# A change to a kernel

A Trainium2 kernel in raw Bass. Each change is traced through the code before it is run; then its result is given, and at the end why.

## The inputs

From the reference program:

~~~python
kernel_name = 'mk_seq_preln_d1_jaxref_r8_2855b1'
~~~

The reference program's inputs, by name, type and shape:

~~~text
L0_attn_x: float32 [1, 2048, 128]
L0_attn_Wq: float32 [128, 128]
L0_attn_Wk: float32 [128, 128]
L0_attn_Wv: float32 [128, 128]
L0_attn_Wo: float32 [128, 128]
L0_ffn_wqkv: float32 [2, 128, 1536]
L0_ffn_q_scale: float32 [2, 64]
L0_ffn_k_scale: float32 [2, 64]
L0_ffn_wo: float32 [2, 512, 128]
L0_ffn_ln_g: float32 [2, 128]
L0_ffn_ln_b: float32 [2, 128]
L0_ffn_w1: float32 [2, 128, 682]
L0_ffn_b1: float32 [2, 682]
L0_ffn_w2: float32 [2, 341, 128]
L0_ffn_b2: float32 [2, 128]
~~~

## The kernel

This version passes the check below. Parts that the changes do not touch are left out, as marked.

~~~python
from contextlib import ExitStack
import numpy as np
import concourse.bass as bass
from concourse import mybir
F32 = mybir.dt.float32
BF16 = mybir.dt.bfloat16
ALU = mybir.AluOpType
ACT = mybir.ActivationFunctionType
X_AXIS = mybir.AxisListType.X
P = 128
S = 2048
D = 128
T = S // P
BLK = 512
NB = S // BLK
TPB = BLK // P
H = 16
DH = D // H
PAIRS = H // 2
GROUPS = H // 4
HALF = 64
SPLIT = 6 * DH
# ... lines 23 to 29 stand in the diff
WIN = 64
INNER = LH * LD
HID = 341
HCH = (128, 128, 85)
LAYERS = 2
KEYS = WIN + P
def max_units(q, g):
    return [(t, pair, c, par) for t in range(TPB * q, TPB * (q + 1)) for pair in (2 * g, 2 * g + 1)
            for c in range(t // TPB + 1) for par in range(2)]
def share(units, i, n):
    return units[len(units) * i // n:len(units) * (i + 1) // n]
def build(nc, a, out):
    with ExitStack() as ctx:
        def sb(name, shape, dt=F32):
            return ctx.enter_context(nc.sbuf_tensor(name, shape, dt))
        keep = {
            "ps": ctx.enter_context(nc.psum_tensor("ps", [P, 8, BLK], F32)),
            "x": sb("x_rows", [P, T, D]),
            "ident": sb("ident", [P, P]),
            "identb": sb("identb", [P, P], BF16),
            "half": sb("minus_half", [P, 16]),
# ... lines 51 to 58 left out
def first_attention(nc, ctx, a, keep):
    def sb(name, shape, dt=F32):
        return ctx.enter_context(nc.sbuf_tensor(name, shape, dt))
    def sem(name):
        return ctx.enter_context(nc.semaphore(name))
    ps, x, ident, identb = keep["ps"], keep["x"], keep["ident"], keep["identb"]
    half, mv, rstd, stat = keep["half"], keep["mv"], keep["rstd"], keep["stat"]
# ... lines 66 to 72 left out
    wo = sb("wo_t", [P, D])
# ... lines 74 to 80 left out
    part = sb("split_part", [P, 2, 2, 3, BLK], BF16)
# ... lines 82 to 87 left out
    rden = sb("rden", [P, 2, H])
    on = sb("o_norm", [P, 2, D])
# ... lines 90 to 95 left out
    s_proj, s_v, s_vc = sem("projected"), sem("v_projected"), sem("v_copied")
# ... lines 97 to 99 left out
    s_ones, s_zero = sem("ones_rows"), sem("stacks_zeroed")
# ... lines 101 to 224 left out
            def turn(b):
                if b >= 2:
                    pe.wait_ge(s_xtc, b - 1)
                for j in range(TPB):
                    t = TPB * b + j
                    pe.wait_ge(s_xn, t + 1)
                    pe.transpose(ps[:, b % 2, j * P:(j + 1) * P], xn[:, t, :], ident[:, :]).then_inc(s_xt, 1)
# ... lines 232 to 251 left out
    OB, SM, RING = 4, 5, 3
    scale = float(DH) ** -0.5
# ... lines 254 to 256 left out
    s_st, s_e, s_av, s_oc = sem("scores"), sem("exps"), sem("values"), sem("out_copied")
# ... lines 258 to 307 left out
            def values(k, kt):
                q, g = CHUNKS[k]
                n = step_at[k] + kt
                off = max(0, kt - TPB * q) * P
                pe.wait_ge(s_e, 2 * n + 2)
                if kt == 0 and k >= 1:
                    pe.wait_ge(s_oc, k)
                for j in range(4):
                    mm = pe.matmul(ps[VW * j:VW * (j + 1), OB, off:BLK], v[:, kt, 4 * g + j, :],
                                   probs[:, n % 2, j // 2, j % 2, 0:BLK - off],
                                   start=kt == 0, stop=kt == TPB * (q + 1) - 1)
                mm.then_inc(s_av, 1)
# ... lines 320 to 341 left out
        def _(act):
            for k, (q, g) in enumerate(CHUNKS):
                for kt in range(n_steps(k)):
                    off = max(0, kt - TPB * q) * P
                    for pr in range(2):
                        n = 2 * (step_at[k] + kt) + pr
                        act.wait_ge(s_st, n + 1)
                        if n >= 4:
                            act.wait_ge(s_av, n // 2 - 1)
                        act.activation(probs[:, n // 2 % 2, pr, :, 0:BLK - off],
                                       ps[:, 2 * (n % 2):2 * (n % 2) + 2, 0:BLK - off], ACT.Exp,
                                       scale=scale).then_inc(s_e, 1)
# ... lines 354 to 368 left out
            def copy_out(k):
                q, g = CHUNKS[k]
                dve.wait_ge(s_av, step_at[k] + n_steps(k))
                dve.tensor_copy(outT[:, g, q * BLK:(q + 1) * BLK], ps[:, OB, :]).then_inc(s_oc, 1)
# ... lines 373 to 391 left out
        def _(sp):
            for k, (q, g) in enumerate(CHUNKS):
                sp.wait_ge(s_smr, turn_slot[k] + 1)
                for w in range(2):
                    for par in range(2):
                        at = HALF * par + SPLIT + w
                        sp.dma_start(qs[at:at + 1, q, 2 * g:2 * g + 2, :],
                                     mrow[2 * par:2 * par + 2, w, :]).then_inc(s_mrow[k % 2], 16)
            for k in (NC - 2, NC - 1):
                sp.wait_ge(s_mrow[k % 2], 64 * (k // 2 + 1))
    s_pick, s_rd, s_on, s_ont, s_ontc, s_y, s_yadd = (sem(n) for n in (
        "picked", "rden_done", "o_normed", "o_turned", "o_turned_copied", "o_projected", "o_added"))
    with nc.Block() as block:
        @block.tensor
        def _(pe):
            def gather(t):
                if t >= 2:
                    pe.wait_ge(s_on, t - 1)
                for g in range(GROUPS):
                    mm = pe.matmul(ps[:, t % 2, 36 * g:36 * (g + 1)], outT[:, g, t * P:(t + 1) * P], pick[:, :],
                                   start=True, stop=True)
                mm.then_inc(s_pick, 1)
            def turn(t):
                pe.wait_ge(s_on, t + 1)
                if t >= 2:
                    pe.wait_ge(s_ontc, t - 1)
                pe.transpose(ps[:, 2 + t % 2, 0:P], on[:, t % 2, :], ident[:, :]).then_inc(s_ont, 1)
            def project(t):
                pe.wait_ge(s_ontc, t + 1)
                if t >= 2:
                    pe.wait_ge(s_yadd, t - 1)
                pe.matmul(ps[:, 4 + t % 2, 0:D], onT[:, (t % 2) * P:(t % 2) * P + P], wo[:, :],
                          start=True, stop=True).then_inc(s_y, 1)
# ... lines 425 to 432 left out
        def _(dve):
            def norm(t):
                dve.wait_ge(s_pick, t + 1)
                got = ps[:, t % 2, 0:H * 9].rearrange("p (h d) -> p h d", d=9)
                dve.reciprocal(rden[:, t % 2, :], got[:, :, DH]).then_inc(s_rd, 1)
# ... lines 438 to 440 left out
                dve.tensor_tensor(on[:, t % 2, :].rearrange("p (h d) -> p h d", d=DH), got[:, :, 0:DH],
                                  rden[:, t % 2, :].unsqueeze(2).to_broadcast([P, H, DH]), ALU.mult).then_inc(s_on, 1)
            def add(t):
                dve.wait_ge(s_y, t + 1)
                dve.tensor_tensor(x[:, t, :], x[:, t, :], ps[:, 4 + t % 2, 0:D], ALU.add).then_inc(s_yadd, 1)
# ... lines 446 to 451 left out
        def _(act):
            for t in range(T):
                act.wait_ge(s_ont, t + 1)
                if t >= 2:
                    act.wait_ge(s_y, t - 1)
                act.activation(onT[:, (t % 2) * P:(t % 2) * P + P], ps[:, 2 + t % 2, 0:P],
                               ACT.Copy).then_inc(s_ontc, 1)
def layers(nc, ctx, a, keep, out):
    def sb(name, shape, dt=F32):
        return ctx.enter_context(nc.sbuf_tensor(name, shape, dt))
    def sem(name):
        return ctx.enter_context(nc.semaphore(name))
    w = {
        "xs": sb("xs", [P, T, D]),
        "xa": sb("xa", [P, T, D]),
        "hT": sb("h_t", [P, WIN + S]),
        "wqkv": sb("wqkv", [P, LAYERS, 3 * INNER]),
        "wo": sb("wo_l", [P, LAYERS, INNER // P, D]),
        "w1": sb("w1", [P, LAYERS, 2 * HID]),
        "w2": sb("w2", [P, LAYERS, len(HCH), D]),
        "gb": sb("ln_gb", [P, LAYERS, 2]),
        "b1": sb("b1", [P, LAYERS, 2, len(HCH)]),
        "b2": sb("b2", [1, LAYERS, D]),
# ... lines 475 to 481 stand in the diff
        "work": sb("work", [P, 7 * 1024]),
    }
    xs, tab, qks = w["xs"], w["tab"], w["qks"]
    x, mv, rstd, stat, half = keep["x"], keep["mv"], keep["rstd"], keep["stat"], keep["half"]
    s_lw, s_tab, s_zero, s_scaled = sem("layer_weights"), sem("tables_in"), sem("pads_zeroed"), sem("tables_scaled")
    s_dve, s_stat, s_pool, s_rstd, s_xs = (sem(n) for n in (
        "l_dve_chain", "l_stats", "l_pool_chain", "l_rstd", "l_xs"))
    with nc.Block() as block:
        @block.sync
        def _(sp):
            for i, n in enumerate(("q_scale", "k_scale")):
                sp.dma_start(qks[:, :, i, :], a[n].unsqueeze(0).to_broadcast([P, LAYERS, LD])).then_inc(s_tab, 16)
            for i in range(2):
                sp.dma_start(tab[:, i, :, :, :], a["xpos"][i]).then_inc(s_tab, 16)
            for dst, src in (
# ... lines 497 to 500 left out
                (w["b2"][:, :, :], a["b2"].unsqueeze(0)),
                (w["onesr"][:, :], a["ones_row"]),
                (w["gb"][:, :, :], a["ln_gb"]),
                (w["b1"][:, :, :, :], a["b1"]),
            ):
                sp.dma_start(dst, src).then_inc(s_lw, 16)
            for layer in range(LAYERS):
                sp.dma_start(w["wo"][:, layer, :, :], a["lwo"][layer].rearrange("(c p) n -> p c n", p=P)).then_inc(s_lw, 16)
                for c, rows in enumerate(HCH):
                    at = c * P
                    sp.dma_start(w["w2"][0:rows, layer, c, :], a["w2"][layer, at:at + rows, :]).then_inc(s_lw, 16)
            sp.wait_ge(s_lw, 16 * (8 + LAYERS * (1 + len(HCH))))
# ... lines 513 to 519 stand in the diff
                scale_table(pool, w, 0, i).then_inc(s_scaled, 1)
                if i == 0:
                    pool.wait_ge(s_stat, 1)
# ... lines 523 to 529 stand in the diff
            count = [0]
            def link(ins):
                count[0] += 1
                ins.then_inc(s_dve, 1)
                dve.wait_ge(s_dve, count[0])
            for t in range(T):
                link(dve.bn_stats(stat[:, t % 2, :], x[:, t, :]))
                ins = dve.bn_aggr(mv[:, t, :], stat[:, t % 2, :])
                if t == T - 1:
                    ins.then_inc(s_stat, 1)
                else:
                    link(ins)
            dve.wait_ge(s_rstd, 1)
            for t in range(T):
                dve.tensor_scalar(xs[:, t, :], x[:, t, :], mv[:, t, 0:1], rstd[:, t:t + 1],
                                  ALU.subtract, ALU.mult).then_inc(s_xs, 1)
# ... lines 546 to 770 stand in the diff
                    cols = slice(n * (LD + 1), (n + 1) * (LD + 1))
                    pe.matmul(ps[:, OB, cols], pa[:, u % 2, n, :], v[:, t, 2 * n + par, :],
                              start=True, stop=False, skip_group_check=True)
                    mm = pe.matmul(ps[WIN:P, OB, cols], pb[:, u % 2, n, :], v[0:WIN, t + 1, 2 * n + par, :],
                                   start=False, stop=True, skip_group_check=True)
# ... lines 776 to 813 stand in the diff
            def divide(u):
                t, par = divmod(u, 2)
                dve.wait_ge(s_av, u + 1)
                got = ps[:, OB, 0:HH * (LD + 1)].rearrange("p (h d) -> p h d", d=LD + 1)
                dve.reciprocal(rden[:, u % 2, :], got[:, :, LD]).then_inc(s_rd, 1)
                dve.wait_ge(s_rd, u + 1)
                if t >= 2:
                    dve.wait_ge(s_ot, t - 1)
# ... lines 822 to 857 stand in the diff
    ps, ident, half, x, rstd, mv = (keep[n] for n in ("ps", "ident", "half", "x", "rstd", "mv"))
    xs, xa, shift = w["xs"], w["xa"], w["shift"]
    stat = ctx.enter_context(nc.sbuf_tensor(f"stat_{layer}", [P, 2, 2, 6], F32))
    work = w["work"]
    hn = work[:, 0:TPB * D].rearrange("p (t c) -> p t c", t=TPB)
    hnT = work[:, 512:512 + 2 * BLK].rearrange("p (b s) -> p b s", b=2)
    gate = work[:, 1536:1536 + 2 * BLK].rearrange("p (b s) -> p b s", b=2)
    hid = work[:, 2560:2560 + 2 * 3 * BLK].rearrange("p (b c s) -> p b c s", b=2, c=3)
    SH, HB, YB = 4, 5, 6
    last = layer == LAYERS - 1
    C = len(HCH)
# ... lines 869 to 875 stand in the diff
            def shift_tokens(t):
                if t >= 1:
                    pe.wait_ge(s_hn, 2 * t)
                pe.matmul(ps[:, SH, 0:D // 2], shift[:, 0, :], xa[:, t, D // 2:D], start=True, stop=t == 0)
                if t >= 1:
                    pe.matmul(ps[:, SH, 0:D // 2], shift[:, 1, :], xa[:, t - 1, D // 2:D], start=False, stop=True
                              ).then_inc(s_sh, 1)
                else:
                    pe.matmul(ps[:, SH, 0:D // 2], shift[:, 0, :], xa[:, t, D // 2:D], start=True, stop=True
                              ).then_inc(s_sh, 1)
            def turn(t):
                pe.wait_ge(s_hn, 2 * t + 2)
                b = t // TPB
                if t % TPB == 0 and b >= 1:
                    pe.wait_ge(s_htc, b)
                mm = pe.transpose(ps[:, HB, t % TPB * P:(t % TPB + 1) * P], hn[:, t % TPB, :], ident[:, :])
                if t % TPB == TPB - 1:
                    mm.then_inc(s_ht, 1)
            def hidden(b, c):
                n = C * b + c
                rows = HCH[c]
# ... lines 897 to 899 left out
                for i in range(2):
                    at = i * HID + c * P
                    mm = pe.matmul(ps[0:rows, 2 * (n % 2) + i, :], w["w1"][:, layer, at:at + rows], hnT[:, b % 2, :],
                                   start=True, stop=True)
                mm.then_inc(s_ag, 1)
            def down(t):
# ... lines 906 to 911 left out
                for c, rows in enumerate(HCH):
                    mm = pe.matmul(dst, hid[0:rows, b % 2, c, t % TPB * P:(t % TPB + 1) * P],
                                   w["w2"][0:rows, layer, c, :], start=False, stop=c == C - 1)
                mm.then_inc(s_y, 1)
# ... lines 916 to 927 left out
        def _(dve):
            def stats(t):
                dve.bn_stats(stat[:, t % 2, 0, :], xa[:, t, 0:D // 2]).then_inc(s_st, 1)
# ... lines 931 to 937 left out
                dve.tensor_scalar(hn[:, t % TPB, 0:D // 2], xa[:, t, 0:D // 2], mv[:, t, 0:1], rstd[:, t:t + 1],
                                  ALU.subtract, ALU.mult).then_inc(s_hn, 1)
                dve.tensor_scalar(hn[:, t % TPB, D // 2:D], ps[:, SH, 0:D // 2], mv[:, t, 0:1], rstd[:, t:t + 1],
                                  ALU.subtract, ALU.mult).then_inc(s_hn, 1)
            def product(b, c):
                n = C * b + c
                rows = HCH[c]
                dve.wait_ge(s_gate, n + 1)
                if b >= 2:
                    dve.wait_ge(s_y, TPB * (b - 1))
                dve.scalar_tensor_tensor(out=hid[0:rows, b % 2, c, :], in0=ps[0:rows, 2 * (n % 2), :],
                                         scalar=w["b1"][0:rows, layer, 0, c:c + 1], in1=gate[0:rows, n % 2, :],
                                         op0=ALU.add, op1=ALU.mult).then_inc(s_hid, 1)
            def add(t):
                dve.wait_ge(s_y, t + 1)
                dve.tensor_tensor(xs[:, t, :], xa[:, t, :], ps[:, YB + t % 2, 0:D], ALU.add).then_inc(s_x, 1)
# ... lines 954 to 964 left out
        def _(pool):
            for t in range(T):
                pool.wait_ge(s_mv, t + 1)
                pool.tensor_scalar(mv[:, t, 1:2], mv[:, t, 1:2], 1e-5, None, ALU.add).then_inc(s_eps, 1)
                pool.wait_ge(s_eps, t + 1)
                pool.tensor_tensor(rstd[:, t:t + 1], mv[:, t, 1:2], half[:, 0:1], ALU.pow).then_inc(s_rs, 1)
            if last:
                for t in range(T):
                    pool.wait_ge(s_x, t + 1)
                    pool.tensor_tensor(x[:, t, :], x[:, t, :], xs[:, t, :], ALU.add).then_inc(s_eps, 1)
        @block.scalar
        def _(act):
            for b in range(NB):
# ... lines 978 to 980 left out
                act.activation(hnT[:, b % 2, :], ps[:, HB, :], ACT.Identity, bias=w["gb"][:, layer, 1:2],
                               scale=w["gb"][:, layer, 0:1]).then_inc(s_htc, 1)
                for c, rows in enumerate(HCH):
                    n = C * b + c
                    act.wait_ge(s_ag, n + 1)
                    if n >= 2:
                        act.wait_ge(s_hid, n - 1)
                    act.activation(gate[0:rows, n % 2, :], ps[0:rows, 2 * (n % 2) + 1, :], ACT.Gelu,
                                   bias=w["b1"][0:rows, layer, 1, c:c + 1]).then_inc(s_gate, 1)
        if last:
            @block.sync
            def _(sp):
# ... lines 993 to 1001 stand in the diff
    c["ident"] = np.eye(P, dtype=f32)
    c["identb"] = np.eye(P, dtype=bf16)
    ahead = np.where(np.arange(P)[None, :] > np.arange(P)[:, None], NEG, 0.0)
    c["mask_q"] = ahead.astype(bf16)
    c["mask_k"] = np.ascontiguousarray(ahead.T).astype(bf16)
    c["ones"] = np.ones((2, PAIRS * S), bf16)
    pick = np.zeros((P, 4 * 9), f32)
    for j in range(4):
        for d in range(9):
# ... lines 1011 to 1016 left out
    rows = np.arange(P) // PAIRS % DH
# ... lines 1018 to 1024 left out
    both = [np.concatenate([m, m], axis=1) for m in (np.cos(ang), np.sin(ang), grow)]
    sign = np.where(np.arange(LD) < LD // 2, 1.0, -1.0)
    tabs = []
    for m in (both[0], both[1] * sign):
        qk = np.stack([m * both[2], m / both[2]], axis=1)
# ... lines 1030 to 1037 left out
def kernel(L0_attn_x, L0_attn_Wq, L0_attn_Wk, L0_attn_Wv, L0_attn_Wo, L0_ffn_wqkv, L0_ffn_q_scale, L0_ffn_k_scale,
# ... lines 1039 to 1043 left out
    turned = order // DH * DH + (order % DH + DH // 2) % DH
# ... lines 1045 to 1053 left out
    for c, rows in enumerate(HCH):
# ... lines 1055 to 1066 left out
~~~

## The check

Each version is built for the chip and then run in the instruction-level simulator with its race detector on. The run must end, and the outputs must be finite and agree with the reference within bounds. A version can fail by a data race, a semaphore race, a deadlock, NaN or inf, wrong values, a read of memory that it has not written, or a refusal by the build. The simulator fills memory that was never written with NaN and refuses most reads of bytes that still belong to an earlier tile. The race detector takes semaphore waits and drains, with what follows from them, as order. Queue order serves between TensorE's matmuls and transposes, except in the row-tile case below; on another engine it does not order a compute instruction's write after an earlier compute instruction's read, whatever the distance. It also counts as data races, when nothing orders them, two engines on one PSUM bank and 32-partition quadrant, reads included; two matmuls from different row tiles of one tiling mode into one bank and quadrant; and two Pool instructions in which different Q7 cores both read or both write the same 16 partitions, the cores being counted from each operand's start partition. A wait on an engine's compute instruction covers its earlier compute instructions. Most reads of SBUF or PSUM bytes last written under another tensor's name are refused, padding included.

## Change 1, to the kernel above

~~~diff
--- before.py
+++ after.py
@@ -23,7 +23,7 @@
 SROWS = SPLIT + 2
 VW = 32
 NEG = -1e30
-CHUNKS = [(q, g) for q in range(NB) for g in range(GROUPS)]
+CHUNKS = [(q, g) for q in (1, 2, 3, 0) for g in range(GROUPS)]
 NC = len(CHUNKS)
 LH = 8
 LD = 64
@@ -475,7 +475,8 @@
         "onesr": sb("ones_row", [1, P]),
         "tab": sb("xpos_tab", [P, 2, T, 2, LD]),
         "qks": sb("qk_scale", [P, LAYERS, 2, LD]),
-        "qkT": sb("qk_t", [P, 2, INNER // P, WIN + S]),
+        "kT": sb("k_t", [P, INNER // P, WIN + S]),
+        "qpad": sb("q_padded", [P, 2, 2, INNER // P, P]),
         "v": sb("v_l", [P, T + 1, LH, LD + 1]),
         "mask": sb("mask_l", [P, 2, KEYS], BF16),
         "shift": sb("shift", [P, 2, P]),
@@ -513,7 +514,11 @@
         @block.gpsimd
         def _(pool):
             pool.memset(w["hT"][:, 0:WIN + 1], 0.0).then_inc(s_zero, 1)
-            pool.memset(w["qkT"][:, 1, :, 0:WIN], 0.0).then_inc(s_zero, 1)
+            pool.memset(w["kT"][:, :, 0:WIN], 0.0).then_inc(s_zero, 1)
+            for par in range(2):
+                pool.wait_ge(s_zero, 2 + par)
+                pool.memset(w["qpad"][HALF * (1 - par):HALF * (2 - par), par, :, :, :], 0.0).then_inc(s_zero, 1)
+            pool.wait_ge(s_zero, 4)
             pool.memset(w["v"][:, :, :, LD:LD + 1], 1.0).then_inc(s_zero, 1)
             pool.wait_ge(s_tab, 16 * 4)
             for i in range(2):
@@ -523,7 +528,7 @@
                     pool.tensor_scalar(rstd[:, :], mv[:, :, 1], 1e-5, None, ALU.add).then_inc(s_pool, 1)
                     pool.wait_ge(s_pool, 1)
                     pool.tensor_tensor(rstd[:, :], rstd[:, :], half[:, :], ALU.pow).then_inc(s_rstd, 1)
-            pool.wait_ge(s_zero, 3)
+            pool.wait_ge(s_zero, 5)
             pool.wait_ge(s_scaled, 2)
         @block.vector
         def _(dve):
@@ -546,225 +551,134 @@
             dve.wait_ge(s_xs, T)
     for layer in range(LAYERS):
         with ExitStack() as part:
-            project_heads(nc, part, keep, w, layer)
-        with ExitStack() as part:
-            window_attention(nc, part, a, keep, w, layer)
+            layer_attention(nc, part, a, keep, w, layer)
         with ExitStack() as part:
             feed_forward(nc, part, keep, w, layer, out)
 def scale_table(pool, w, layer, i):
     t4 = w["tab"][:, i, :, :, :]
     return pool.tensor_tensor(t4, t4, w["qks"][:, layer, :, :].unsqueeze(1).to_broadcast([P, T, 2, LD]), ALU.mult)
-def project_heads(nc, ctx, keep, w, layer):
+def layer_attention(nc, ctx, a, keep, w, layer):
     def sem(name):
         return ctx.enter_context(nc.semaphore(f"{name}_{layer}"))
-    ps, ident, half = keep["ps"], keep["ident"], keep["half"]
-    xs, hT, qkT, v = w["xs"], w["hT"], w["qkT"], w["v"]
+    def sb(name, shape):
+        return ctx.enter_context(nc.sbuf_tensor(f"{name}_l{layer}", shape, F32))
+    ps, ident, identb, half = keep["ps"], keep["ident"], keep["identb"], keep["half"]
+    xs, xa, hT, kT, v, mask = w["xs"], w["xa"], w["hT"], w["kT"], w["v"], w["mask"]
     straight, exchanged = w["tab"][:, 0], w["tab"][:, 1]
     NH = 2 * LH
+    HH = LH // 2
+    U = 2 * T
+    LAG = 3
     work = w["work"][:, :].rearrange("p (n f) -> p n f", n=7)
     sq, hat, turned, plain = work[:, 0, :], work[:, 1:3, :], work[:, 3:5, :], work[:, 5:7, :]
-    norm = ctx.enter_context(nc.sbuf_tensor(f"norms_{layer}", [P, 2, 2, NH], F32))
-    TURN, VB, OUT = 0, 1, 2
+    norm = sb("norms", [P, 2, 2, NH])
+    sub = sb("less_max", [P, 2, HH, KEYS])
+    pa = sb("probs_a", [P, 2, HH, P])
+    pb = sb("probs_b", [WIN, 2, HH, WIN])
+    o = sb("out", [P, 2, INNER])
+    oT = sb("out_t", [P, INNER])
+    nmax = sb("nmax", [P, 2, HH])
+    rden = sb("rden", [P, 2, HH])
+    qpad = w["qpad"]
+    QK, VB, SC, PA, PB, OB = 0, 2, 3, 5, 6, 7
     s_tx, s_h, s_qk, s_v, s_vc, s_sq, s_ss, s_clip, s_inv, s_hat, s_turned, s_plain, s_sum, s_t, s_tc = (
         sem(n) for n in ("x_turned", "h_ready", "qk_ready", "v_ready", "v_copied", "squares", "square_sums", "clipped",
                          "inverse_norms", "normalised", "exchanged_part", "straight_part", "rotated", "qk_turned",
                          "qk_copied"))
-    def heads(ap):
-        return ap.rearrange("p (i h d) -> p i h d", i=2, d=LD)
-    with nc.Block() as block:
-        @block.tensor
-        def _(pe):
-            def turn_x(b):
-                if b >= 1:
-                    pe.wait_ge(s_h, 2 * b)
-                for j in range(TPB):
-                    mm = pe.transpose(ps[:, TURN, j * P:(j + 1) * P], xs[:, TPB * b + j, :], ident[:, :])
-                mm.then_inc(s_tx, 1)
-            def project(t):
-                pe.wait_ge(s_h, 2 * (t // TPB + 1))
-                if t >= 2:
-                    pe.wait_ge(s_hat, t - 1)
-                    pe.wait_ge(s_sq, t - 1)
-                at = WIN + t * P
-                for i in range(2):
-                    mm = pe.matmul(ps[:, 4 + 2 * (t % 2) + i, :], hT[:, at:at + P],
-                                   w["wqkv"][:, layer, i * INNER:(i + 1) * INNER], start=True, stop=True)
-                mm.then_inc(s_qk, 1)
-            def values(t):
-                rows = P if t < T else WIN
-                pe.wait_ge(s_h, 2 * min(t // TPB + 1, NB))
-                if t >= 1:
-                    pe.wait_ge(s_vc, t)
-                pe.matmul(ps[0:rows, VB, :], hT[:, t * P:t * P + rows], w["wqkv"][:, layer, 2 * INNER:3 * INNER],
-                          start=True, stop=True).then_inc(s_v, 1)
-            def turn(t):
-                pe.wait_ge(s_sum, t + 1)
-                if t >= 1:
-                    pe.wait_ge(s_tc, t)
-                for n in range(2 * INNER // P):
-                    mm = pe.transpose(ps[:, OUT + n // 4, n % 4 * P:(n % 4 + 1) * P],
-                                      hat[:, t % 2, n * P:(n + 1) * P], ident[:, :])
-                mm.then_inc(s_t, 1)
-            turn_x(0)
-            for i in range(T + 2):
-                if i < T:
-                    if i % TPB == 2 and i // TPB + 1 < NB:
-                        turn_x(i // TPB + 1)
-                    project(i)
-                if i < T + 1:
-                    values(i)
-                if i >= 2:
-                    turn(i - 2)
-        @block.scalar
-        def _(act):
-            def copy_h(b):
-                act.wait_ge(s_tx, b + 1)
-                at = WIN + b * BLK
-                act.activation(hT[0:D // 2, at:at + BLK], ps[0:D // 2, TURN, :], ACT.Copy).then_inc(s_h, 1)
-                n = BLK if b < NB - 1 else BLK - 1
-                act.activation(hT[D // 2:D, at + 1:at + 1 + n], ps[D // 2:D, TURN, 0:n], ACT.Copy).then_inc(s_h, 1)
-            def copy_qk(t):
-                act.wait_ge(s_t, t + 1)
-                at = WIN + t * P
-                act.activation(qkT[:, :, :, at:at + P],
-                               ps[:, OUT:OUT + 2, :].rearrange("p i (n q) -> p i n q", q=P), ACT.Copy).then_inc(s_tc, 1)
-            copy_h(0)
-            for i in range(T + 2):
-                if i < T:
-                    if i % TPB == 2 and i // TPB + 1 < NB:
-                        copy_h(i // TPB + 1)
-                    act.wait_ge(s_qk, i + 1)
-                    if i >= 1:
-                        act.wait_ge(s_ss, i)
-                    act.activation(sq, ps[:, 4 + 2 * (i % 2):6 + 2 * (i % 2), :].rearrange("p a b -> p (a b)"),
-                                   ACT.Square).then_inc(s_sq, 1)
-                if i < T + 1:
-                    rows = P if i < T else WIN
-                    act.wait_ge(s_v, i + 1)
-                    act.activation(v[0:rows, i, :, 0:LD], ps[0:rows, VB, :].rearrange("p (h d) -> p h d", d=LD),
-                                   ACT.Copy).then_inc(s_vc, 1)
-                if i >= 2:
-                    copy_qk(i - 2)
-            act.wait_ge(s_tc, T)
-        @block.gpsimd
-        def _(pool):
-            def plain_part(t):
-                pool.wait_ge(s_hat, t + 1)
-                if t >= 2:
-                    pool.wait_ge(s_sum, t - 1)
-                pool.tensor_tensor(heads(plain[:, t % 2, :]), heads(hat[:, t % 2, :]),
-                                   straight[:, t].unsqueeze(2).to_broadcast([P, 2, LH, LD]), ALU.mult).then_inc(s_plain, 1)
-            for t in range(T):
-                pool.wait_ge(s_ss, t + 1)
-                pool.tensor_scalar(norm[:, t % 2, 0, :], norm[:, t % 2, 0, :], 1e-24, None, ALU.max).then_inc(s_clip, 1)
-                pool.wait_ge(s_clip, t + 1)
-                if t >= 2:
-                    pool.wait_ge(s_hat, t - 1)
-                pool.tensor_tensor(norm[:, t % 2, 1, :], norm[:, t % 2, 0, :], half[:, :], ALU.pow).then_inc(s_inv, 1)
-                if t >= 1:
-                    plain_part(t - 1)
-            plain_part(T - 1)
-        @block.vector
-        def _(dve):
-            def sums(t):
-                dve.wait_ge(s_sq, t + 1)
-                if t >= 2:
-                    dve.wait_ge(s_inv, t - 1)
-                dve.tensor_reduce(norm[:, t % 2, 0, :], sq.rearrange("p (h d) -> p h d", d=LD), X_AXIS,
-                                  ALU.add).then_inc(s_ss, 1)
-            def normalise(t):
-                dve.wait_ge(s_inv, t + 1)
-                if t >= 2:
-                    dve.wait_ge(s_t, t - 1)
-                qk = ps[:, 4 + 2 * (t % 2):6 + 2 * (t % 2), :].rearrange("p i (h d) -> p (i h) d", d=LD)
-                dve.tensor_tensor(hat[:, t % 2, :].rearrange("p (h d) -> p h d", d=LD), qk,
-                                  norm[:, t % 2, 1, :].unsqueeze(2).to_broadcast([P, NH, LD]), ALU.mult).then_inc(s_hat, 1)
-            def rotate(t):
-                dve.wait_ge(s_hat, t + 1)
-                for k in range(2):
-                    a, b = k * LD // 2, (1 - k) * LD // 2
-                    dve.tensor_tensor(heads(turned[:, t % 2, :])[:, :, :, b:b + LD // 2],
-                                      heads(hat[:, t % 2, :])[:, :, :, a:a + LD // 2],
-                                      exchanged[:, t, :, a:a + LD // 2].unsqueeze(2).to_broadcast([P, 2, LH, LD // 2]),
-                                      ALU.mult).then_inc(s_turned, 1)
-                dve.wait_ge(s_turned, 2 * t + 2)
-                dve.wait_ge(s_plain, t + 1)
-                dve.tensor_tensor(hat[:, t % 2, :], turned[:, t % 2, :], plain[:, t % 2, :], ALU.add).then_inc(s_sum, 1)
-            sums(0)
-            for t in range(T):
-                normalise(t)
-                if t + 1 < T:
-                    sums(t + 1)
-                rotate(t)
-def window_attention(nc, ctx, a, keep, w, layer):
-    def sem(name):
-        return ctx.enter_context(nc.semaphore(f"{name}_{layer}"))
-    ps, ident, identb = keep["ps"], keep["ident"], keep["identb"]
-    xs, xa, qkT, v, mask = w["xs"], w["xa"], w["qkT"], w["v"], w["mask"]
-    HH = LH // 2
-    work = w["work"]
-    sub = work[:, 0:2 * HH * KEYS].rearrange("p (b h k) -> p b h k", b=2, h=HH)
-    at = 2 * HH * KEYS
-    pa = work[:, at:at + 2 * HH * P].rearrange("p (b h q) -> p b h q", b=2, h=HH)
-    at += 2 * HH * P
-    pb = work[0:WIN, at:at + 2 * HH * WIN].rearrange("p (b h q) -> p b h q", b=2, h=HH)
-    at += 2 * HH * WIN
-    o = work[:, at:at + 2 * INNER].rearrange("p (b f) -> p b f", b=2)
-    at += 2 * INNER
-    oT = work[:, at:at + INNER]
-    U = 2 * T
-    nmax = ctx.enter_context(nc.sbuf_tensor(f"nmax_{layer}", [P, 2, HH], F32))
-    rden = ctx.enter_context(nc.sbuf_tensor(f"rden_l{layer}", [P, 2, HH], F32))
-    PA, PB, OB, YB = 4, 5, 6, 7
     s_s, s_nm, s_sub, s_e, s_pa, s_pb, s_pac, s_pbc, s_av, s_rd, s_o, s_ot, s_otc, s_y, s_xa = (
         sem(n) for n in ("w_scores", "w_max", "w_less_max", "w_exp", "w_turned_a", "w_turned_b", "w_copied_a",
                          "w_copied_b", "w_values", "w_rden", "w_out", "w_out_turned", "w_out_copied", "w_projected",
                          "w_added"))
     s_tab, s_scaled = sem("w_tables_in"), sem("w_tables_scaled")
+    def heads(ap):
+        return ap.rearrange("p (i h d) -> p i h d", i=2, d=LD)
+    ROUNDS = T + LAG + 3
     with nc.Block() as block:
         if layer + 1 < LAYERS:
             @block.sync
             def _(sp):
+                sp.wait_ge(s_plain, T)
+                sp.wait_ge(s_turned, 2 * T)
                 for i in range(2):
                     sp.dma_start(w["tab"][:, i, :, :, :], a["xpos"][i]).then_inc(s_tab, 16)
-            @block.gpsimd
-            def _(pool):
-                pool.wait_ge(s_tab, 32)
-                for i in range(2):
-                    scale_table(pool, w, layer + 1, i).then_inc(s_scaled, 1)
-                pool.wait_ge(s_scaled, 2)
         @block.tensor
         def _(pe):
+            def turn_x(b):
+                if b >= 1:
+                    pe.wait_ge(s_vc, TPB * (b - 1) + 1)
+                for j in range(TPB):
+                    mm = pe.transpose(ps[:, VB, j * P:(j + 1) * P], xs[:, TPB * b + j, :], ident[:, :])
+                mm.then_inc(s_tx, 1)
+            def project(t):
+                pe.wait_ge(s_h, 2 * (t // TPB + 1))
+                if t >= 2:
+                    pe.wait_ge(s_tc, 3 * (t - 1))
+                elif t == 1:
+                    pe.wait_ge(s_hat, 1)
+                    pe.wait_ge(s_sq, 1)
+                at = WIN + t * P
+                for i in range(2):
+                    mm = pe.matmul(ps[:, QK + i, :], hT[:, at:at + P],
+                                   w["wqkv"][:, layer, i * INNER:(i + 1) * INNER], start=True, stop=True)
+                mm.then_inc(s_qk, 1)
+            def turn(t):
+                pe.wait_ge(s_sum, t + 1)
+                pe.wait_ge(s_hat, min(t + 2, T))
+                pe.wait_ge(s_sq, min(t + 2, T))
+                if t == T - 1:
+                    pe.wait_ge(s_tc, 3 * t)
+                for n in range(2 * INNER // P):
+                    mm = pe.transpose(ps[:, QK + n // 4, n % 4 * P:(n % 4 + 1) * P],
+                                      hat[:, t % 2, n * P:(n + 1) * P], ident[:, :])
+                mm.then_inc(s_t, 1)
+            def project_values(t):
+                rows = P if t < T else WIN
+                pe.wait_ge(s_h, 2 * min(t // TPB + 1, NB))
+                if t % TPB == 1 and t // TPB + 1 < NB:
+                    pe.wait_ge(s_h, 2 * (t // TPB + 2))
+                if t >= 1:
+                    pe.wait_ge(s_vc, t)
+                pe.matmul(ps[0:rows, VB, :], hT[:, t * P:t * P + rows], w["wqkv"][:, layer, 2 * INNER:3 * INNER],
+                          start=True, stop=True).then_inc(s_v, 1)
             def scores(u):
                 t, par = divmod(u, 2)
-                if u >= 2:
-                    pe.wait_ge(s_sub, u - 1)
-                rows = slice(HALF * par, HALF * (par + 1))
+                if u >= 1:
+                    pe.wait_ge(s_sub, u)
+                pe.wait_ge(s_tc, 3 * (t + 1))
                 for b in range(2):
-                    bank = ps[:, 2 * (u % 2) + b, 0:2 * KEYS].rearrange("p (h k) -> p h k", h=2)
+                    bank = ps[:, SC + b, 0:2 * KEYS].rearrange("p (h k) -> p h k", h=2)
                     for j in range(2):
                         n = 2 * b + j
-                        pe.matmul(bank[:, j, :], qkT[rows, 0, n, WIN + t * P:WIN + (t + 1) * P],
-                                  qkT[rows, 1, n, t * P:t * P + KEYS], start=j == 0, stop=False, skip_group_check=True)
+                        pe.matmul(bank[:, j, :], qpad[:, par, t % 2, n, :], kT[:, n, t * P:t * P + KEYS],
+                                  start=j == 0, stop=False, skip_group_check=True)
                     m = mask[:, min(t, 1):min(t, 1) + 1, :].to_broadcast([P, 2, KEYS])
                     mm = pe.matmul(bank, identb[:, :], m, start=False, stop=True, skip_group_check=True)
                 mm.then_inc(s_s, 1)
-            def turn(u):
+            def turn_probs(u):
+                t, par = divmod(u, 2)
                 pe.wait_ge(s_e, u + 1)
                 if u >= 1:
                     pe.wait_ge(s_pac, u)
+                if par == 0 and t >= 2:
+                    pe.wait_ge(s_otc, t - 1)
+                elif par == 0 and t == 1:
                     pe.wait_ge(s_pbc, u)
-                for n in range(HH):
-                    mm = pe.transpose(ps[:, PA, n * P:(n + 1) * P], sub[:, u % 2, n, 0:P], ident[:, :])
-                mm.then_inc(s_pa, 1)
+                elif par == 1 and t >= 2:
+                    pe.wait_ge(s_xa, t - 1)
+                elif par == 1:
+                    pe.wait_ge(s_pbc, u)
                 for n in range(HH):
                     mm = pe.transpose(ps[0:WIN, PB, n * WIN:(n + 1) * WIN], sub[WIN:P, u % 2, n, P:KEYS],
                                       ident[WIN:P, WIN:P])
                 mm.then_inc(s_pb, 1)
+                for n in range(HH):
+                    mm = pe.transpose(ps[:, PA, n * P:(n + 1) * P], sub[:, u % 2, n, 0:P], ident[:, :])
+                mm.then_inc(s_pa, 1)
             def values(u):
                 t, par = divmod(u, 2)
                 pe.wait_ge(s_pac, u + 1)
                 pe.wait_ge(s_pbc, u + 1)
+                pe.wait_ge(s_vc, t + 2)
                 if u >= 1:
                     pe.wait_ge(s_o, u)
                 for n in range(HH):
@@ -776,38 +690,172 @@
                 mm.then_inc(s_av, 1)
             def turn_out(t):
                 pe.wait_ge(s_o, 2 * t + 2)
+                pe.wait_ge(s_pbc, min(2 * t + 4, U))
                 if t >= 1:
                     pe.wait_ge(s_xa, t)
                 for c in range(INNER // P):
-                    mm = pe.transpose(ps[:, YB, c * P:(c + 1) * P], o[:, t % 2, c * P:(c + 1) * P], ident[:, :])
+                    mm = pe.transpose(ps[:, PB, c * P:(c + 1) * P], o[:, t % 2, c * P:(c + 1) * P], ident[:, :])
                 mm.then_inc(s_ot, 1)
-            def project(t):
+            def project_out(t):
                 pe.wait_ge(s_otc, t + 1)
+                pe.wait_ge(s_pbc, min(2 * t + 5, U))
                 for c in range(INNER // P):
-                    mm = pe.matmul(ps[:, YB, 0:D], oT[:, c * P:(c + 1) * P], w["wo"][:, layer, c, :],
+                    mm = pe.matmul(ps[:, PB, 0:D], oT[:, c * P:(c + 1) * P], w["wo"][:, layer, c, :],
                                    start=c == 0, stop=c == INNER // P - 1)
                 mm.then_inc(s_y, 1)
-            for i in range(U + 5):
-                if i < U:
-                    scores(i)
-                if 0 <= i - 1 < U:
-                    turn(i - 1)
-                if i >= 4 and i % 2 == 0 and i // 2 - 2 < T:
-                    project(i // 2 - 2)
-                if 0 <= i - 2 < U:
-                    values(i - 2)
-                if i >= 3 and i % 2 == 1 and (i - 3) // 2 < T:
-                    turn_out((i - 3) // 2)
+            turn_x(0)
+            for i in range(ROUNDS):
+                u = 2 * (i - LAG)
+                if 0 <= u < U:
+                    scores(u)
+                if i % TPB == 1 and i // TPB + 1 < NB:
+                    turn_x(i // TPB + 1)
+                if 0 <= i - 2 < T:
+                    turn(i - 2)
+                if 0 <= u - 1 < U:
+                    turn_probs(u - 1)
+                if i < T:
+                    project(i)
+                if 0 <= u - 2 < U:
+                    values(u - 2)
+                if 0 <= u - 4 < U:
+                    turn_out(u // 2 - 2)
+                u += 1
+                if 0 <= u < U:
+                    scores(u)
+                if 0 <= u - 1 < U:
+                    turn_probs(u - 1)
+                if i < T + 1:
+                    project_values(i)
+                if 0 <= u - 2 < U:
+                    values(u - 2)
+                if 0 <= u - 5 < U:
+                    project_out(u // 2 - 2)
+        @block.scalar
+        def _(act):
+            def copy_h(b):
+                act.wait_ge(s_tx, b + 1)
+                at = WIN + b * BLK
+                act.activation(hT[0:D // 2, at:at + BLK], ps[0:D // 2, VB, :], ACT.Copy).then_inc(s_h, 1)
+                n = BLK if b < NB - 1 else BLK - 1
+                act.activation(hT[D // 2:D, at + 1:at + 1 + n], ps[D // 2:D, VB, 0:n], ACT.Copy).then_inc(s_h, 1)
+            def square(t):
+                act.wait_ge(s_qk, t + 1)
+                if t >= 1:
+                    act.wait_ge(s_ss, t)
+                act.activation(sq, ps[:, QK:QK + 2, :].rearrange("p a b -> p (a b)"), ACT.Square).then_inc(s_sq, 1)
+            def copy_values(t):
+                rows = P if t < T else WIN
+                act.wait_ge(s_v, t + 1)
+                act.activation(v[0:rows, t, :, 0:LD], ps[0:rows, VB, :].rearrange("p (h d) -> p h d", d=LD),
+                               ACT.Copy).then_inc(s_vc, 1)
+            def copy_qk(t):
+                act.wait_ge(s_t, t + 1)
+                if t >= 2:
+                    act.wait_ge(s_s, 2 * (t - 1))
+                at = WIN + t * P
+                for par in range(2):
+                    rows = slice(HALF * par, HALF * (par + 1))
+                    act.activation(qpad[rows, par, t % 2, :, :],
+                                   ps[rows, QK, :].rearrange("p (n q) -> p n q", q=P), ACT.Copy).then_inc(s_tc, 1)
+                act.activation(kT[:, :, at:at + P], ps[:, QK + 1, :].rearrange("p (n q) -> p n q", q=P),
+                               ACT.Copy).then_inc(s_tc, 1)
+            def exp(u):
+                act.wait_ge(s_sub, u + 1)
+                act.activation(sub[:, u % 2, :, :], sub[:, u % 2, :, :], ACT.Exp, scale=8.0).then_inc(s_e, 1)
+            def copy_probs(u):
+                if u >= 2:
+                    act.wait_ge(s_av, u - 1)
+                act.wait_ge(s_pb, u + 1)
+                act.activation(pb[:, u % 2].rearrange("p h q -> p (h q)"), ps[0:WIN, PB, 0:HH * WIN],
+                               ACT.Copy).then_inc(s_pbc, 1)
+                act.wait_ge(s_pa, u + 1)
+                act.activation(pa[:, u % 2].rearrange("p h q -> p (h q)"), ps[:, PA, :], ACT.Copy).then_inc(s_pac, 1)
+            def copy_out(t):
+                act.wait_ge(s_ot, t + 1)
+                if t >= 1:
+                    act.wait_ge(s_y, t)
+                act.activation(oT[:, :], ps[:, PB, :], ACT.Copy).then_inc(s_otc, 1)
+            copy_h(0)
+            for i in range(ROUNDS):
+                u = 2 * (i - LAG)
+                if i % TPB == 1 and i // TPB + 1 < NB:
+                    copy_h(i // TPB + 1)
+                if 0 <= i - 2 < T:
+                    copy_qk(i - 2)
+                if 0 <= u - 1 < U:
+                    copy_probs(u - 1)
+                if 0 <= u < U:
+                    exp(u)
+                if i < T:
+                    square(i)
+                if 0 <= u - 4 < U:
+                    copy_out(u // 2 - 2)
+                u += 1
+                if 0 <= u - 1 < U:
+                    copy_probs(u - 1)
+                if 0 <= u < U:
+                    exp(u)
+                if i < T + 1:
+                    copy_values(i)
+        @block.gpsimd
+        def _(pool):
+            def inverse_norm(t):
+                pool.wait_ge(s_ss, t + 1)
+                pool.tensor_scalar(norm[:, t % 2, 0, :], norm[:, t % 2, 0, :], 1e-24, None, ALU.max).then_inc(s_clip, 1)
+                pool.wait_ge(s_clip, t + 1)
+                if t >= 2:
+                    pool.wait_ge(s_hat, t - 1)
+                pool.tensor_tensor(norm[:, t % 2, 1, :], norm[:, t % 2, 0, :], half[:, :], ALU.pow).then_inc(s_inv, 1)
+            def plain_part(t):
+                pool.wait_ge(s_hat, t + 1)
+                if t >= 2:
+                    pool.wait_ge(s_sum, t - 1)
+                pool.tensor_tensor(heads(plain[:, t % 2, :]), heads(hat[:, t % 2, :]),
+                                   straight[:, t].unsqueeze(2).to_broadcast([P, 2, LH, LD]), ALU.mult).then_inc(s_plain, 1)
+            for t in range(T):
+                inverse_norm(t)
+                plain_part(t)
+            if layer + 1 < LAYERS:
+                pool.wait_ge(s_tab, 32)
+                for i in range(2):
+                    scale_table(pool, w, layer + 1, i).then_inc(s_scaled, 1)
+                pool.wait_ge(s_scaled, 2)
         @block.vector
         def _(dve):
+            def sums(t):
+                dve.wait_ge(s_sq, t + 1)
+                if t >= 2:
+                    dve.wait_ge(s_inv, t - 1)
+                dve.tensor_reduce(norm[:, t % 2, 0, :], sq.rearrange("p (h d) -> p h d", d=LD), X_AXIS,
+                                  ALU.add).then_inc(s_ss, 1)
+            def normalise(t):
+                dve.wait_ge(s_inv, t + 1)
+                if t >= 2:
+                    dve.wait_ge(s_t, t - 1)
+                qk = ps[:, QK:QK + 2, :].rearrange("p i (h d) -> p (i h) d", d=LD)
+                dve.tensor_tensor(hat[:, t % 2, :].rearrange("p (h d) -> p h d", d=LD), qk,
+                                  norm[:, t % 2, 1, :].unsqueeze(2).to_broadcast([P, NH, LD]), ALU.mult).then_inc(s_hat, 1)
+            def exchange(t):
+                dve.wait_ge(s_hat, t + 1)
+                for k in range(2):
+                    a, b = k * LD // 2, (1 - k) * LD // 2
+                    dve.tensor_tensor(heads(turned[:, t % 2, :])[:, :, :, b:b + LD // 2],
+                                      heads(hat[:, t % 2, :])[:, :, :, a:a + LD // 2],
+                                      exchanged[:, t, :, a:a + LD // 2].unsqueeze(2).to_broadcast([P, 2, LH, LD // 2]),
+                                      ALU.mult).then_inc(s_turned, 1)
+            def rotate(t):
+                dve.wait_ge(s_turned, 2 * t + 2)
+                dve.wait_ge(s_plain, t + 1)
+                dve.tensor_tensor(hat[:, t % 2, :], turned[:, t % 2, :], plain[:, t % 2, :], ALU.add).then_inc(s_sum, 1)
             def less_max(u):
                 dve.wait_ge(s_s, u + 1)
-                got = ps[:, 2 * (u % 2):2 * (u % 2) + 2, 0:2 * KEYS].rearrange("p b (h k) -> p b h k", h=2)
+                got = ps[:, SC:SC + 2, 0:2 * KEYS].rearrange("p b (h k) -> p b h k", h=2)
                 dve.tensor_reduce(nmax[:, u % 2, :].rearrange("p (b h) -> p b h", b=2), got, X_AXIS, ALU.max,
                                   negate=True).then_inc(s_nm, 1)
                 dve.wait_ge(s_nm, u + 1)
                 if u >= 2:
-                    dve.wait_ge(s_pb, u - 1)
+                    dve.wait_ge(s_pa, u - 1)
                 dve.tensor_tensor(sub[:, u % 2].rearrange("p (b h) k -> p b h k", b=2), got,
                                   nmax[:, u % 2, :].rearrange("p (b h) -> p b h", b=2).unsqueeze(3)
                                   .to_broadcast([P, 2, 2, KEYS]), ALU.add).then_inc(s_sub, 1)
@@ -822,36 +870,30 @@
                 dve.tensor_tensor(o[:, t % 2, :].rearrange("p (h a d) -> p h a d", a=2, d=LD)[:, :, par, :],
                                   got[:, :, 0:LD], rden[:, u % 2, :].unsqueeze(2).to_broadcast([P, HH, LD]),
                                   ALU.mult).then_inc(s_o, 1)
-            for i in range(U + 5):
-                if i < U:
-                    less_max(i)
-                if i >= 4 and i % 2 == 0 and i // 2 - 2 < T:
-                    t = i // 2 - 2
-                    dve.wait_ge(s_y, t + 1)
-                    dve.tensor_tensor(xa[:, t, :], xs[:, t, :], ps[:, YB, 0:D], ALU.add).then_inc(s_xa, 1)
-                if 0 <= i - 2 < U:
-                    divide(i - 2)
-        @block.scalar
-        def _(act):
-            for i in range(U + 4):
-                if i < U:
-                    act.wait_ge(s_sub, i + 1)
-                    act.activation(sub[:, i % 2, :, :], sub[:, i % 2, :, :], ACT.Exp, scale=8.0).then_inc(s_e, 1)
-                if 0 <= i - 1 < U:
-                    u = i - 1
-                    act.wait_ge(s_pa, u + 1)
-                    if u >= 2:
-                        act.wait_ge(s_av, u - 1)
-                    act.activation(pa[:, u % 2].rearrange("p h q -> p (h q)"), ps[:, PA, :], ACT.Copy).then_inc(s_pac, 1)
-                    act.wait_ge(s_pb, u + 1)
-                    act.activation(pb[:, u % 2].rearrange("p h q -> p (h q)"), ps[0:WIN, PB, 0:HH * WIN],
-                                   ACT.Copy).then_inc(s_pbc, 1)
-                if i >= 3 and i % 2 == 1 and (i - 3) // 2 < T:
-                    t = (i - 3) // 2
-                    act.wait_ge(s_ot, t + 1)
-                    if t >= 1:
-                        act.wait_ge(s_y, t)
-                    act.activation(oT, ps[:, YB, :], ACT.Copy).then_inc(s_otc, 1)
+            def add(t):
+                dve.wait_ge(s_y, t + 1)
+                dve.tensor_tensor(xa[:, t, :], xs[:, t, :], ps[:, PB, 0:D], ALU.add).then_inc(s_xa, 1)
+            for i in range(ROUNDS):
+                u = 2 * (i - LAG)
+                if 0 <= i - 1 < T:
+                    exchange(i - 1)
+                if 0 <= u < U:
+                    less_max(u)
+                if i < T:
+                    sums(i)
+                if 0 <= u - 2 < U:
+                    divide(u - 2)
+                u += 1
+                if 0 <= i - 1 < T:
+                    rotate(i - 1)
+                if i < T:
+                    normalise(i)
+                if 0 <= u < U:
+                    less_max(u)
+                if 0 <= u - 2 < U:
+                    divide(u - 2)
+                if 0 <= u - 5 < U:
+                    add(u // 2 - 2)
 def feed_forward(nc, ctx, keep, w, layer, out):
     def sem(name):
         return ctx.enter_context(nc.semaphore(f"{name}_{layer}"))
@@ -869,7 +911,7 @@
     s_sh, s_st, s_mv, s_eps, s_rs, s_hn, s_ht, s_htc, s_ag, s_gate, s_hid, s_y, s_x = (
         sem(n) for n in ("f_shifted", "f_stats", "f_mean_var", "f_eps", "f_rstd", "f_normed", "f_turned", "f_copied",
                          "f_hidden", "f_gate", "f_product", "f_out", "f_added"))
-    s_store = [sem(f"stored{b}") for b in range(NB)]
+    s_store = sem("stored")
     with nc.Block() as block:
         @block.tensor
         def _(pe):
@@ -993,9 +1035,8 @@
                 for b in range(NB):
                     sp.wait_ge(s_eps, T + TPB * (b + 1))
                     sp.dma_start(out[b * BLK:(b + 1) * BLK, :].rearrange("(t p) c -> p t c", p=P),
-                                 x[:, TPB * b:TPB * (b + 1), :]).then_inc(s_store[b], 16)
-                for b in range(NB):
-                    sp.wait_ge(s_store[b], 16)
+                                 x[:, TPB * b:TPB * (b + 1), :]).then_inc(s_store, 16)
+                sp.wait_ge(s_store, 16 * NB)
 def shape_constants():
     f32, bf16 = np.float32, mybir.dt.np(BF16)
     c = {}
~~~

### Trace

1. Hunks in order.
 - `CHUNKS` runs q as 1, 2, 3, 0.
 - `qkT` becomes `kT` plus `qpad`.
 - Pool zeroes `kT` and half of each `qpad` parity; `s_zero` now ends at 5.
 - `project_heads` and `window_attention` fuse into `layer_attention`: PSUM QK=0-1, VB=2, SC=3-4, PA=5, PB=6, OB=7, with 22 rounds and LAG=3.
 - `sub`, `pa`, `pb`, `o`, `oT` become own tensors.
 - The table reload moves into the fused block.
 - The four `s_store` semaphores become one.

2. Chunk order. For q=1 `values` takes kt=0..7, `start=kt == 0` with off=0, stop at 7; the last q=0 takes kt 0..3. `copy_out` uses `step_at[k] + n_steps(k)` and writes the column block of its own q, and `gather` runs in a later block. The sync loop counts by k: 16 chunks, eight per parity, final wait 64·8. The scheduling of `max_units` is in lines left out, so only the printed indices, which go by k, can be checked.

3. Space. `qkT` took 2·4·2112·4 = 67584 B; `kT` takes 33792 and `qpad` 8192, which frees 25600. The new tensors take 6144+4096+2048+4096+2048 = 18432 B plus small ones. The total does not grow.

4. Zeroing. Do the memsets that start at partition 64 clash with those at 0, given that Q7 cores count from the start partition? The hT and kT memsets both start at 0. Then `wait_ge(s_zero, 2 + par)` holds par 0 until 2 and par 1 until 3, and `wait_ge(s_zero, 4)` precedes the `v` memset. Every change of start partition has a wait. Par 0 zeroes rows 64:128 and `copy_qk` fills 0:64; par 1 is the mirror. So the K=128 score product equals the old half product, and the zeros survive into layer 1.

5. QK banks. In round i, PE does `turn(i-2)`, then `project(i)`.
 - `turn(t)` waits `s_hat` and `s_sq` ≥ t+2, so `project(t+1)`'s data has been read by both ACT and DVE.
 - `project(t)` waits `s_tc` ≥ 3(t-1), that is all three copies of tile t-2.
 - Round 1 uses `s_hat` 1 and `s_sq` 1. At t=15, round 17, the extra `s_tc` ≥ 45 stands in for a missing `project(16)`.
 - `square` and `normalise` read the same banks, and DVE follows through `s_sq`, `s_ss`, `s_inv`. Reads included, the banks are ordered.

6. VB. `turn_x(1)` in round 1 waits `s_vc` ≥ 1; `turn_x(2)` in round 5 waits 5; both are the previous round's copy. `project_values(1)` then waits `s_h` ≥ 4, after both halves of `copy_h(1)`. `project_values(4)` reads hT columns 512..639 and waits `s_h` ≥ 4, covering block 1. Tile 16 uses 64 rows and `s_h` ≥ 8.

7. PB has three users; the order with v=2(i-3) is `turn_probs(v-1)`, `turn_out(i-5)`, `turn_probs(v)`, `project_out(i-5)`.
 - Odd `turn_probs`, tile t=i-4: the previous user is `project_out(i-6)`, read by `add`; it waits `s_xa` ≥ t-1 = i-5. At t=1, in round 5, no output exists and `s_pbc` ≥ 3 closes it.
 - `turn_out(t)` waits `s_pbc` ≥ 2t+4 = v.
 - Even `turn_probs`, tile i-3, waits `s_otc` ≥ i-4, the copy of `turn_out(i-5)`.
 - `project_out(t)` waits `s_pbc` ≥ 2t+5 = v+1.
 - In round 19 the limit is 32: `turn_probs(31)` is the last one, and `s_otc` covers the rest. In round 20 t=15 waits `s_xa` ≥ 15, done in round 19.
 Each handover between PE, ACT and DVE has its wait.

8. Other banks. SC: `scores(u)` waits `s_sub` ≥ u. PA: `s_pac` ≥ u. OB: `s_o` ≥ u. The half-row transposes into PB all come from rows 64:128, and the `pb` matmul from rows 0:64 goes to OB, so no two row tiles of one mode share a bank.

9. SBUF reuse.
 - `qpad` slot t%2: `copy_qk(t)` waits `s_s` ≥ 2(t-1), past both scores of tile t-2. `kT` writes tile t, while pending scores read up to tile t-1.
 - `sub`: `less_max` waits `s_pa` ≥ u-1, and PA transposes now follow PB ones, so both reads are covered.
 - `pa`, `pb`: `s_av` ≥ u-1 precedes both copies. `oT`: `s_y` ≥ t. `o`: `s_ot` ≥ t-1.
 - `turned`: `exchange(t)` waits `s_hat` ≥ t+1, whose instruction follows `rotate(t-2)` on DVE. `plain`: `s_sum` ≥ t-1. `hat`: `normalise(t)` waits `s_t` ≥ t-1; the earlier reads end in `s_turned` and `s_plain`, which `rotate` awaited.
 - `nmax`: `s_s` ≥ u+1 comes from a `scores(u)` that waited on `less_max(u-1)`. `rden`: `s_av` ≥ u+1 comes through `s_o` ≥ u.
 - `sq`: `s_ss` ≥ t. `norm`: `s_inv` and `s_hat` ≥ t-1.
 No rewrite is left resting on queue order.

10. Does a steady round deadlock? Take i=8, v=10.
 - `scores(10)` needs `s_sub` 10 and `s_tc` 18, both from round 7. `turn(6)` needs `s_sum` 7, `s_hat` 8, `s_sq` 8: round 7. ACT `copy_qk(6)` follows with `s_s` ≥ 10, and `turn_probs(9)` needs `exp(9)` of round 7 and `s_xa` ≥ 3, the `add(2)` of round 7.
 - `project(8)` needs `s_tc` 21, now met. ACT does `copy_probs(9)`, `exp(10)` after `less_max(10)`, then `square(8)`.
 - DVE `sums(8)`, then `divide(8)` after `values(8)`, whose copies are from round 7.
 - `turn_out(3)` needs `s_o` 8 (round 7) and `s_pbc` 10 (this round's `copy_probs(9)`); `copy_out(3)` follows.
 - `scores(11)` needs `s_sub` 11; `turn_probs(10)` needs `s_e` 11 and `s_otc` 4, both issued earlier on ACT.
 - `rotate(7)` needs `plain_part(7)`, which Pool runs before `inverse_norm(8)`; `normalise(8)` then needs `s_inv` 9 and `s_t` 7. `less_max(11)` frees `exp(11)`, `project_values(8)` frees `copy_values(8)`, and `values(9)` needs `divide(8)`.
 The round drains.

11. Tail. `turn(15)` is in round 17, `scores(30)` in 18 with `s_tc` 48, `values(31)` in 19 with `s_vc` 17 (copied in round 16), `project_out(15)` and `add(15)` in 20. Nothing is skipped.

12. Tables. `sp.wait_ge(s_plain, T)` and `s_turned` ≥ 32 come after every read of `tab`; Pool waits for the whole 32 before scaling. The store semaphore is waited only at 16·4, the full total of its four DMAs, so no partial count is used. As the Trainium skill's DMA page warns, only the full increment proves landing, and these waits take only full sums.

13. Removed end wait `act.wait_ge(s_tc, T)`: do the consumers still have an order? They are now in the same block, through `s_tc` ≥ 3(t+1) in `scores`. `kT`, `qpad`, `sub`, `pa`, `pb`, `oT` are each written under their new names before their reads.

14. Weighing: no fault is found. The riskiest new access is the three-way sharing of bank PB, closed by `pe.wait_ge(s_pbc, min(2 * t + 5, U))`, `s_otc` and `s_xa`. What remains uncertain is the unseen scheduling behind the new chunk order. The version is expected to pass.

Verdict before the run: it passes the check (chance of passing: 83 in 100).

### Result

The version passed the check.

## Why change 1 passed

A near version failed with a data race:

~~~text
RaceCondition: Serialization hazard (Pool instruction with Q7 core 4 writing SBUF partitions 64-79 then Pool instruction with Q7 core 0 writing SBUF partitions 64-79): the earlier instruction is Pool instruction #22 and engine Pool is only synchronized with Pool instructions through #20 when the current instruction issues; two Q7 cores both reading, or both writing, the same 16 SBUF partitions at the same time can corrupt data and hang the Pool engine (seen on trn2 hardware). Make the Pool engine wait for the earlier instruction's completion before it issues the current one.
Earlier instruction:
[cut]
~~~

From that version to this one:

~~~diff
--- before.py
+++ after.py
@@ -517,5 +517,7 @@
             pool.memset(w["kT"][:, :, 0:WIN], 0.0).then_inc(s_zero, 1)
             for par in range(2):
+                pool.wait_ge(s_zero, 2 + par)
                 pool.memset(w["qpad"][HALF * (1 - par):HALF * (2 - par), par, :, :, :], 0.0).then_inc(s_zero, 1)
+            pool.wait_ge(s_zero, 4)
             pool.memset(w["v"][:, :, :, LD:LD + 1], 1.0).then_inc(s_zero, 1)
             pool.wait_ge(s_tab, 16 * 4)
@@ -604,5 +606,5 @@
             def turn_x(b):
                 if b >= 1:
-                    pe.wait_ge(s_vc, TPB * (b - 1) + 2)
+                    pe.wait_ge(s_vc, TPB * (b - 1) + 1)
                 for j in range(TPB):
                     mm = pe.transpose(ps[:, VB, j * P:(j + 1) * P], xs[:, TPB * b + j, :], ident[:, :])
@@ -633,5 +635,5 @@
                 rows = P if t < T else WIN
                 pe.wait_ge(s_h, 2 * min(t // TPB + 1, NB))
-                if t % TPB == 3 and t // TPB + 1 < NB:
+                if t % TPB == 1 and t // TPB + 1 < NB:
                     pe.wait_ge(s_h, 2 * (t // TPB + 2))
                 if t >= 1:
~~~

The easiest place to break was the Pool start-up sequence. `w["kT"][:, :, 0:WIN]` is cleared from partition 0, so core 4 writes partitions 64-79. The par 0 clear of `qpad`, on rows `HALF * (1 - par):HALF * (2 - par)`, starts at partition 64, so core 0 writes those same partitions.

The near version issued it with no wait. The message names the cores in that order: core 4, then core 0, with the earlier instruction #22 and Pool synchronized only through #20. It does not print the two lines; the pair is likely the `kT` clear, then the par 0 `qpad` clear.

In this version `pool.wait_ge(s_zero, 2 + par)` is 2 for par 0, met only once the `hT` and `kT` clears have both incremented. For par 1 it is 3, so the par 0 clear is finished before Pool goes back to partition 0. `pool.wait_ge(s_zero, 4)` then precedes the `v` memset over all 128 partitions; it also covers the par 1 clear.

The rule comes from the check and the message: two Q7 cores that both write the same 16 partitions need a completion wait or an explicit drain between the instructions, and cores count from each operand's start partition. The Trainium skill supports the need: consecutive Pool instructions are no barrier between cores.

The trace in hindsight. The forecast was right. Step 4 decided it: it asked whether clears starting at partitions 64 and 0 clash, and closed that with `wait_ge(s_zero, 2 + par)` and `wait_ge(s_zero, 4)`, the lines the near version lacked. The closing step ranked bank PB as riskiest; its handovers in step 7 recount correctly, for example `s_pbc` 2t+4 = v and `s_otc` i-4 in round i. The byte sums (25600 freed, 18432 added) and the round 8 values also hold.

Step 2 rested on left-out lines for the scheduling behind the new `CHUNKS` order; the pass settles that doubt for the simulator. A run of this version on a chip: not run.

To carry over. When a change adds Pool instructions whose operands start at a different partition from their neighbours', map the Q7 cores from each start and look for a completion wait or an explicit drain wherever different cores write the same 16 partitions.
